# Embedding gather, two feature-interaction layers and a top MLP for a recommender

A Trainium2 kernel in raw Bass, and a series of changes to it. Each change is traced through the code, then its result is given.

The kernel processes 1024 samples as 128 chunks of 8, and `software_pipeline` runs each engine's `step` over them unrolled by six. `gpsimd` gathers embedding rows pair of chunks by pair, and `sync` stores them to `emb_rows` and loads the shifted copies `near`, `far`, `rem_a` and `rem_b`. `gpsimd` and `vector` form the products, `scalar` makes rounded high parts, ReLUs and sums, and `tensor` accumulates both interaction layers in `acc1` and `acc2`. A three-layer MLP over the pooled features and the dense inputs ends the kernel. Every order between engines, and between Pool instructions that need one, comes from semaphore counts written by hand.

## The inputs

The reference program's inputs, by name, type and shape:

~~~text
dense_ctx: float32 [1024, 16]
ids: int32 [1024, 32]
tbl_0: float32 [1250, 64]
tbl_1: float32 [12500, 64]
tbl_2: float32 [12500, 64]
tbl_3: float32 [125000, 64]
tbl_4: float32 [125000, 64]
tbl_5: float32 [12500, 64]
tbl_6: float32 [125000, 64]
tbl_7: float32 [1250, 64]
tbl_8: float32 [1000, 64]
tbl_9: float32 [12500, 64]
tbl_10: float32 [1000, 64]
tbl_11: float32 [12500, 64]
tbl_12: float32 [1250, 64]
tbl_13: float32 [1000, 64]
tbl_14: float32 [12500, 64]
tbl_15: float32 [1250, 64]
tbl_16: float32 [1000, 64]
tbl_17: float32 [12500, 64]
tbl_18: float32 [1000, 64]
tbl_19: float32 [1250, 64]
tbl_20: float32 [1250, 64]
tbl_21: float32 [1000, 64]
tbl_22: float32 [1000, 64]
tbl_23: float32 [12500, 64]
tbl_24: float32 [1000, 64]
tbl_25: float32 [1250, 64]
tbl_26: float32 [1250, 64]
tbl_27: float32 [1250, 64]
tbl_28: float32 [1000, 64]
tbl_29: float32 [1000, 64]
tbl_30: float32 [1000, 64]
tbl_31: float32 [1000, 64]
W_top1: float32 [208, 512]
b_top1: float32 [512]
W_top2: float32 [512, 256]
b_top2: float32 [256]
W_top3: float32 [256, 1]
L0_rec_W1: float32 [128, 1024]
L0_rec_b1: float32 [128]
L0_rec_W2: float32 [128, 2048]
L0_rec_b2: float32 [128]
~~~

## The kernel

This version passes the check below.

~~~python
import concourse.bass as bass
from concourse import mybir
from contextlib import ExitStack
B = 1024
F = 32
D = 64
O = 128
H = 64
DENSE = 16
HID1, HID2 = 512, 256
M1, M2 = HID1 // 128, HID2 // 128
P = 128
CB = 8
N = CB * D
CHUNKS = B // CB
PAIRS = CHUNKS // 2
BT = B // P
GS = P // F
PAIR_GATHERS = 2 * CB // GS
ROW = B * D + 1024
SH = P // F
HALF = F // 2
REM = 2 * HALF
K1 = HALF // SH
K2 = F // SH - K1
A2 = H // F
T_NEAR = A2 * K1
T_SPLIT = T_NEAR + K2
U = 6
def build_dlrm(nc, a):
    fp32 = mybir.dt.float32
    fp32r = mybir.dt.float32r
    i32 = mybir.dt.int32
    ALU = mybir.AluOpType
    ACT = mybir.ActivationFunctionType
    ctx = ExitStack()
    with ctx:
        def sb(name, shape, dt=fp32):
            return ctx.enter_context(nc.sbuf_tensor(name, shape, dt))
        def ps(name, shape):
            return ctx.enter_context(nc.psum_tensor(name, shape, fp32))
        def sem(name):
            return ctx.enter_context(nc.semaphore(name))
        emb = nc.dram_tensor("emb_rows", [2 * F, ROW], fp32, kind="Internal")
        ids_n = sb("ids_n", [PAIRS, GS, PAIR_GATHERS, F], i32)
        ids_f = sb("ids_f", [PAIRS, PAIR_GATHERS, F * GS])
        table_row = sb("table_row", [P, 1])
        idx_all = sb("idx_all", [P, PAIR_GATHERS, PAIRS], i32)
        idx = [sb(f"idx_{s}", [P, PAIR_GATHERS], i32) for s in range(3)]
        gathered = [sb(f"gathered_{s}", [P, PAIR_GATHERS, D]) for s in range(3)]
        ident = sb("ident", [P, P])
        bias1 = sb("bias1", [P, 1])
        bias2 = sb("bias2", [P, 1])
        w1T = sb("w1T", [P, K1, O])
        w1remT = sb("w1remT", [3 * REM, 2, O], fp32r)
        w2T = sb("w2T", [P, K2, O])
        w2hi = sb("w2hi", [P, T_SPLIT, O], fp32r)
        w2lo = sb("w2lo", [P, T_SPLIT, O], fp32r)
        w16hi = sb("w16hi", [P, HALF], fp32r)
        h0 = [sb(f"h0_{s}", [P, N]) for s in range(2)]
        near = [sb(f"near_{s}", [P, K1, N]) for s in range(3)]
        far = [sb(f"far_{s}", [P, K2, N]) for s in range(2)]
        rem_a = sb("rem_a", [REM, N])
        rem_b = sb("rem_b", [REM, N])
        rem_prod = sb("rem_prod", [REM, N])
        rem_parts = sb("rem_parts", [3 * REM, N], fp32r)
        prod1 = sb("prod1", [P, K1, N])
        x1 = sb("x1", [H, N])
        x1rep = sb("x1rep", [P, A2, N])
        pnear = sb("pnear", [P, A2, K1, N])
        pfar = sb("pfar", [P, A2, K2, N])
        phi = sb("phi", [P, T_SPLIT, N], fp32r)
        plo = sb("plo", [P, T_SPLIT, N], fp32r)
        z1 = sb("z1", [P, B])
        z2 = sb("z2", [P, B])
        dense_n = sb("dense_n", [P, BT, DENSE])
        wt1a = sb("wt1a", [P, HID1])
        wt1b = sb("wt1b", [P, HID1])
        wt2 = sb("wt2", [P, HID1 // P, HID2])
        wt3 = sb("wt3", [P, HID2 // P])
        bt1 = sb("bt1", [P, HID1 // P])
        bt2 = sb("bt2", [P, HID2 // P])
        y = sb("y", [1, B])
        acc1 = [ps(f"acc1_{s}", [P, N]) for s in range(2)]
        acc2 = [ps(f"acc2_{s}", [P, N]) for s in range(2)]
        x1p = [ps(f"x1p_{s}", [P, A2 * N]) for s in range(2)]
        tp = [x1p[1][:, h * N:(h + 1) * N] for h in range(2)]
        top_acc = [acc1[0], acc1[1], tp[0], tp[1]]
        w1n = near[2][:, 0:2, :].rearrange("o a n -> o (a n)")
        w1rem = [near[2][:, 2, 3 * REM * u:3 * REM * (u + 1)] for u in range(2)]
        w2n = far[1][:, :, :].rearrange("o a n -> o (a n)")
        w1wide = prod1[:, :, :].rearrange("o a n -> o (a n)")
        w2wide = pnear[:, :, :, :].rearrange("o a k n -> o (a k n)")
        w2staged = pfar[:, 0, :, :]
        w1staged = pfar[:, 1, 0, :]
        hid1 = [pnear[:, 0, :, :], pnear[:, 1, :, :]]
        hid2 = [prod1[:, 2 * h:2 * h + 2, :] for h in range(2)]
        w1_in = sem("w1_in")
        w2_in = sem("w2_in")
        small_in = sem("small_in")
        top_in = sem("top_in")
        ids_in = sem("ids_in")
        ids_float = sem("ids_float")
        ids_turned = sem("ids_turned")
        idx_all_ready = sem("idx_all_ready")
        idx_ready = sem("idx_ready")
        lookups_begun = sem("lookups_begun")
        rows_gathered = [sem(f"rows_gathered_{s}") for s in range(3)]
        emb_stored = sem("emb_stored")
        top_zero = sem("top_zero")
        ident_zero = sem("ident_zero")
        ident_ready = sem("ident_ready")
        w1_step = sem("w1_step")
        w1_staged = sem("w1_staged")
        w1_second = sem("w1_second")
        w2_wide = sem("w2_wide")
        w2_second = sem("w2_second")
        far_staged = sem("far_staged")
        near_staged = sem("near_staged")
        part_hi = sem("part_hi")
        tp_filled = sem("tp_filled")
        tp_copied = sem("tp_copied")
        near_in = [sem(f"near_in_{s}") for s in range(3)]
        far_in = [sem(f"far_in_{s}") for s in range(2)]
        x1rep_in = sem("x1rep_in")
        x1p_ready = sem("x1p_ready")
        rem_in = sem("rem_in")
        rem_prod_ready = sem("rem_prod_ready")
        rem_hi_ready = sem("rem_hi_ready")
        rem_lo_ready = sem("rem_lo_ready")
        stores_begun = sem("stores_begun")
        copies_begun = sem("copies_begun")
        p1_ready = sem("p1_ready")
        pnear_ready = sem("pnear_ready")
        pfar_ready = sem("pfar_ready")
        hi_near_ready = sem("hi_near_ready")
        hi_far_ready = sem("hi_far_ready")
        lo_near_ready = sem("lo_near_ready")
        lo_far_ready = sem("lo_far_ready")
        hi_near_used = sem("hi_near_used")
        far_used = sem("far_used")
        lo_used = sem("lo_used")
        acc1_ready = sem("acc1_ready")
        acc2_ready = sem("acc2_ready")
        x1_ready = sem("x1_ready")
        z1_ready = sem("z1_ready")
        z2_ready = sem("z2_ready")
        dense_placed = sem("dense_placed")
        top_mm = sem("top_mm")
        top_ready = sem("top_ready")
        y_mm = sem("y_mm")
        y_ready = sem("y_ready")
        y_stored = sem("y_stored")
        GATHERS = 16 * PAIR_GATHERS
        STORES = 16 * 2
        LOADS = 16 * (1 + K1)
        SMALL_DMAS = 3
        TOP_DMAS = 7
        def diagonals(wide, shift, row0=0):
            base = wide[:, 64 * row0 + shift:64 * row0 + shift + 1]
            return bass.AP(base.tensor, base.offset, [list(base.ap[0]), [SH, K1], [65, F], [1, SH]])
        def in_tiles(staged):
            return staged.rearrange("o (k i q) -> o k i q", k=K1, i=F)
        def columns(staged):
            return [staged[:, k * P:(k + 1) * P] for k in range(K1)]
        def flat(t):
            return t.rearrange("p k o -> p (k o)")
        W1_TURN = (columns(w1staged), P)
        REM_TURN = (w1rem, 3 * REM)
        FAR_TURNS = [(columns(w2staged[:, h, :]), P) for h in range(A2)]
        NEAR_TURNS = [(columns(w2staged[:, A2 + h, :]), P) for h in range(A2)]
        DENSE_TURNS = [([dense_n[:, 4 * h + t, :] for t in range(4)], DENSE) for h in range(2)]
        N_TURNS = 2 + len(FAR_TURNS) + len(NEAR_TURNS) + len(DENSE_TURNS)
        def software_pipeline(eng, step):
            for c in range(U):
                step(c, 0, c, c)
            turns = CHUNKS // U - 1
            with eng.Fori(1, turns) as turn:
                for u in range(U):
                    step(turn * U + u, turn, u, None)
            for c in range(turns * U, CHUNKS):
                step(c, c // U, c % U, c)
        def within(at, ahead):
            return at is None or at + ahead < CHUNKS
        def begun(at):
            return at is None or at > 0
        block = ctx.enter_context(nc.Block())
        @block.gpsimd
        def _(pool):
            nc.gpsimd.memset(ident[:, :], 0.0).then_inc(ident_zero, 1)
            pool.wait_ge(ident_zero, 1)
            nc.gpsimd.affine_select(out=ident[:, :], in_=ident[:, :], compare_op=ALU.not_equal, fill=1.0,
                                    base=0, pattern=[[-1, P]], channel_multiplier=1).then_inc(ident_ready, 1)
            nc.gpsimd.memset(wt1a[0:H, :], 0.0)
            nc.gpsimd.memset(z1[0:H, :], 0.0).then_inc(top_zero, 1)
            pool.wait_ge(idx_all_ready, 1)
            def place_idx(pair, s):
                nc.gpsimd.tensor_copy(idx[s][:, :].unsqueeze(2), idx_all[:, :, bass.ds(pair, 1)]).then_inc(idx_ready, 1)
                pool.wait_ge(idx_ready, pair + 1)
                pool.sem_inc(lookups_begun, 1)
            def gather(g, s):
                nc.gpsimd.indirect_dma_start(
                    out=gathered[s][:, g, :], out_offset=None, in_=a["tables"],
                    in_offset=bass.IndirectOffsetOnAxis(ap=idx[s][:, g:g + 1], axis=0)).then_inc(rows_gathered[s], 16)
            def remainder_products(pair):
                pool.wait_ge(rem_in, 32 * pair + 32)
                pool.wait_ge(rem_lo_ready, pair)
                nc.gpsimd.tensor_tensor(rem_prod[:, :], rem_a[:, :], rem_b[:, :], ALU.mult).then_inc(rem_prod_ready, 1)
            for pair in range(3):
                place_idx(pair, pair)
                for g in range(PAIR_GATHERS):
                    gather(g, pair)
            def step(c, turn, u, at):
                pair, odd = turn * (U // 2) + u // 2, u % 2
                if within(at, 2):
                    pool.wait_ge(acc1_ready, c + 2)
                    pool.wait_ge(near_in[(u + 2) % 3], LOADS * (turn * (U // 3)) + LOADS * ((u + 2) // 3 + 1))
                    nc.gpsimd.tensor_tensor(prod1[:, :, :], near[(u + 2) % 3][:, :, :],
                                            h0[odd][:, :].unsqueeze(1).to_broadcast([P, K1, N]), ALU.mult
                                            ).then_inc(p1_ready, 1)
                if odd and within(at, 3):
                    remainder_products(pair + 2)
                if not odd and within(at, 2):
                    pool.wait_ge(rem_hi_ready, pair + 2)
                    pool.wait_ge(p1_ready, c + 3)
                    nc.gpsimd.tensor_tensor(rem_parts[2 * REM:3 * REM, :], rem_prod[:, :],
                                            rem_parts[0:REM, :].bitcast(fp32), ALU.subtract).then_inc(rem_lo_ready, 1)
                    pool.wait_ge(rem_lo_ready, pair + 2)
                if within(at, 7 - odd):
                    if not odd:
                        pool.wait_ge(emb_stored, STORES * pair + STORES)
                        place_idx(pair + 3, u // 2)
                    for g in range(2 * odd, 2 * odd + 2):
                        gather(g, u // 2)
            remainder_products(1)
            software_pipeline(pool, step)
        @block.sync
        def _(sp):
            sp.dma_start(ids_n[:, :, :, :], a["ids"].rearrange("(r q g) f -> r q g f", q=GS, g=PAIR_GATHERS)
                         ).then_inc(ids_in, 16)
            sp.dma_start(table_row[:, :], a["table_rows"]).then_inc(ids_in, 16)
            sp.dma_start(w1n, a["L0_rec_W1"]).then_inc(w1_in, 16)
            sp.dma_start(w2n, a["L0_rec_W2"]).then_inc(w2_in, 16)
            sp.dma_start(bias1[:, :], a["L0_rec_b1"].rearrange("(p one) -> p one", one=1)).then_inc(small_in, 16)
            sp.dma_start(bias2[:, :], a["L0_rec_b2"].rearrange("(p one) -> p one", one=1)).then_inc(small_in, 16)
            sp.dma_start(dense_n[:, :, :], a["dense_ctx"].rearrange("(t p) c -> p t c", p=P)).then_inc(small_in, 16)
            def load_near(col, s2, s3):
                sp.dma_start(h0[s2][:, :], bass.AP(emb, col, [[ROW, F], [0, SH], [1, N]])).then_inc(near_in[s3], 16)
                for k in range(K1):
                    src = bass.AP(emb, SH * k * ROW + col, [[ROW, F], [ROW, SH], [1, N]])
                    sp.dma_start(near[s3][:, k, :], src).then_inc(near_in[s3], 16)
            def load_far(col, s):
                for k in range(K2):
                    src = bass.AP(emb, SH * (K1 + k) * ROW + col, [[ROW, F], [ROW, SH], [1, N]])
                    sp.dma_start(far[s][:, k, :], src).then_inc(far_in[s], 16)
            def load_rem(col):
                for t, f0 in ((rem_a, 0), (rem_b, HALF)):
                    src = bass.AP(emb, f0 * ROW + col, [[ROW, HALF], [N, 2], [1, N]])
                    sp.dma_start(t[:, :], src).then_inc(rem_in, 16)
            def replicate_x1():
                for h in range(A2):
                    src = x1[F * h:F * (h + 1), :].unsqueeze(1).to_broadcast([F, SH, N])
                    sp.dma_start(x1rep[:, h, :], src).then_inc(x1rep_in, 16)
            def store_rows(pair, s, fills):
                sp.wait_ge(rows_gathered[s], GATHERS * fills)
                sp.sem_inc(stores_begun, 1)
                for f0 in (0, F):
                    dst = bass.AP(emb, f0 * ROW + pair * (2 * N), [[ROW, F], [PAIR_GATHERS * D, GS], [1, PAIR_GATHERS * D]])
                    sp.dma_start(dst, gathered[s][:, :, :]).then_inc(emb_stored, 16)
            store_rows(0, 0, 1)
            sp.wait_ge(emb_stored, STORES)
            load_rem(0)
            load_near(0, 0, 0)
            load_far(0, 0)
            load_near(N, 1, 1)
            store_rows(1, 1, 1)
            sp.wait_ge(x1_ready, 1)
            replicate_x1()
            sp.wait_ge(w2_wide, 1)
            sp.wait_ge(w2_second, 1)
            load_far(N, 1)
            sp.wait_ge(emb_stored, 2 * STORES)
            sp.wait_ge(rem_prod_ready, 1)
            load_rem(2 * N)
            sp.wait_ge(tp_copied, 2)
            sp.wait_ge(p1_ready, 1)
            load_near(2 * N, 0, 2)
            sp.wait_ge(top_zero, 1)
            sp.dma_start(wt1a[0:DENSE, :], a["W_top1"][2 * O - H:2 * O - H + DENSE, :]).then_inc(top_in, 16)
            sp.dma_start(wt1a[H:P, :], a["W_top1"][0:O - H, :]).then_inc(top_in, 16)
            sp.dma_start(wt1b[:, :], a["W_top1"][O - H:2 * O - H, :]).then_inc(top_in, 16)
            sp.dma_start(wt2[:, :, :], a["W_top2"].rearrange("(k p) n -> p k n", p=P)).then_inc(top_in, 16)
            with nc.allow_non_contiguous_dma(reason="short columns of biases"):
                sp.dma_start(wt3[:, :], a["W_top3"].rearrange("(k p) one -> p (k one)", p=P)).then_inc(top_in, 16)
                sp.dma_start(bt1[:, :], a["b_top1"].rearrange("(k p) -> p k", p=P)).then_inc(top_in, 16)
                sp.dma_start(bt2[:, :], a["b_top2"].rearrange("(k p) -> p k", p=P)).then_inc(top_in, 16)
            def step(c, turn, u, at):
                pair, odd = turn * (U // 2) + u // 2, u % 2
                if within(at, 1):
                    sp.wait_ge(x1_ready, c + 2)
                    sp.sem_inc(copies_begun, 1)
                    sp.wait_ge(x1p_ready, c + 1)
                    replicate_x1()
                if odd and within(at, 3):
                    sp.wait_ge(emb_stored, STORES * pair + 3 * STORES)
                    sp.wait_ge(rem_prod_ready, pair + 2)
                    load_rem((c + 3) * N)
                if within(at, 3):
                    sp.wait_ge(pnear_ready, c + 1)
                    sp.wait_ge(p1_ready, c + 2)
                    load_near((c + 3) * N, 1 - odd, u % 3)
                if within(at, 2):
                    sp.wait_ge(pfar_ready, c + 1)
                    load_far((c + 2) * N, odd)
                if not odd and within(at, 5):
                    store_rows(pair + 2, (u // 2 + 2) % 3, turn + (u // 2 + 2) // 3 + 1)
            software_pipeline(sp, step)
            sp.wait_ge(y_ready, 2)
            sp.dma_start(a["out"].rearrange("b one -> one b"), y[:, :]).then_inc(y_stored, 16)
            sp.wait_ge(y_stored, 16)
        @block.vector
        def _(dve):
            dve.wait_ge(ids_in, 32)
            nc.vector.tensor_copy(ids_f[:, :, :].rearrange("r g (f q) -> r g f q", q=GS),
                                  ids_n[:, :, :, :].rearrange("r q g f -> r g f q")).then_inc(ids_float, 1)
            dve.wait_ge(ids_turned, 1)
            nc.vector.tensor_scalar(idx_all[:, :, :], tp[0][:, 0:PAIR_GATHERS * PAIRS].rearrange(
                "p (g r) -> p g r", g=PAIR_GATHERS), table_row[:, :], None, ALU.add).then_inc(idx_all_ready, 1)
            dve.wait_ge(w1_in, 16)
            w1im = w1n.rearrange("o (i m) -> o i m", i=F)
            w1mi = w1n.rearrange("o (m i) -> o i m", i=F)
            wide1 = w1wide.rearrange("o (i m) -> o i m", m=2 * F)
            nc.vector.tensor_tensor(wide1[:, :, 0:F], w1im, w1mi, ALU.add)
            nc.vector.tensor_tensor(wide1[:, :, F:2 * F], w1im, w1mi, ALU.add)
            for u in range(2):
                last = nc.vector.memset(w1rem[u], 0.0)
            last.then_inc(w1_step, 1)
            dve.wait_ge(w1_step, 1)
            nc.vector.tensor_copy(w1wide[:, 0:65 * (F - 1) + 1:65], w1n[:, 0:(F + 1) * (F - 1) + 1:F + 1]).then_inc(w1_step, 1)
            w16 = w1wide[:, HALF:HALF + 65 * (HALF - 1) + 1:65]
            nc.vector.tensor_copy(w16hi[:, :], w16).then_inc(w1_step, 1)
            dve.wait_ge(w1_step, 3)
            nc.vector.tensor_copy(in_tiles(w1staged), diagonals(w1wide, 0)).then_inc(w1_staged, 1)
            for u in range(2):
                hi0, lo1, hi2 = (w1rem[u][:, b * REM + u:(b + 1) * REM:2] for b in range(3))
                nc.vector.tensor_copy(hi0, w16hi[:, :].bitcast(fp32))
                nc.vector.tensor_tensor(lo1, w16, w16hi[:, :].bitcast(fp32), ALU.subtract)
                last = nc.vector.tensor_copy(hi2, w16hi[:, :].bitcast(fp32))
            last.then_inc(w1_second, 1)
            dve.wait_ge(w2_in, 16)
            wide2 = w2wide.rearrange("o (h m) -> o h m", m=2 * F)
            nc.vector.tensor_copy(wide2[:, :, 0:F], w2n.rearrange("o (h m) -> o h m", m=F)).then_inc(w2_wide, 1)
            dve.wait_ge(w2_wide, 1)
            dve.wait_ge(w2_second, 1)
            for h in range(A2):
                last = nc.vector.tensor_copy(in_tiles(w2staged[:, h, :]), diagonals(w2wide, SH * K1, F * h))
            last.then_inc(far_staged, 1)
            dve.wait_ge(tp_filled, 1)
            nc.vector.tensor_copy(flat(w1T[:, :, :]), tp[0][:, 0:K1 * P]).then_inc(tp_copied, 1)
            dve.wait_ge(tp_filled, 2)
            nc.vector.tensor_copy(flat(w1remT[:, :, :]), tp[1][0:3 * REM, 0:2 * P]).then_inc(tp_copied, 1)
            dve.wait_ge(tp_filled, 3)
            nc.vector.tensor_copy(flat(w2T[:, :, :]), tp[0][:, :]).then_inc(tp_copied, 1)
            for h in range(T_SPLIT // K1):
                hi, lo = (flat(w[:, K1 * h:K1 * (h + 1), :]) for w in (w2hi, w2lo))
                dve.wait_ge(tp_filled, 4 + h)
                nc.vector.tensor_copy(hi, tp[1 - h % 2][:, :]).then_inc(part_hi, 1)
                dve.wait_ge(part_hi, h + 1)
                nc.vector.tensor_tensor(lo, tp[1 - h % 2][:, :], hi.bitcast(fp32), ALU.subtract).then_inc(tp_copied, 1)
            dve.wait_ge(top_zero, 1)
            for h in range(2):
                dve.wait_ge(tp_filled, 7 + h)
                last = nc.vector.tensor_copy(z1[0:DENSE, h * N:(h + 1) * N], tp[h][0:DENSE, :])
                last.then_inc(tp_copied, 1)
            last = None
            def products1(s):
                dve.wait_ge(near_in[s], LOADS)
                nc.vector.tensor_tensor(prod1[:, :, :], near[s][:, :, :],
                                        h0[s][:, :].unsqueeze(1).to_broadcast([P, K1, N]), ALU.mult).then_inc(p1_ready, 1)
            dve.wait_ge(rem_in, 32)
            nc.vector.tensor_tensor(rem_prod[:, :], rem_a[:, :], rem_b[:, :], ALU.mult).then_inc(rem_prod_ready, 1)
            dve.wait_ge(rem_hi_ready, 1)
            nc.vector.tensor_tensor(rem_parts[2 * REM:3 * REM, :], rem_prod[:, :],
                                    rem_parts[0:REM, :].bitcast(fp32), ALU.subtract).then_inc(rem_lo_ready, 1)
            products1(0)
            dve.wait_ge(acc1_ready, 1)
            products1(1)
            def products2(out, h0part, s, k):
                return nc.vector.tensor_tensor(
                    out, h0part.unsqueeze(1).to_broadcast([P, A2, k, N]),
                    x1p[s][:, :].rearrange("p (a n) -> p a n", a=A2).unsqueeze(2).to_broadcast([P, A2, k, N]), ALU.mult)
            def low(parts, whole):
                return nc.vector.tensor_tensor(plo[:, parts, :], whole.rearrange("p a k n -> p (a k) n"),
                                               phi[:, parts, :].bitcast(fp32), ALU.subtract)
            def step(c, turn, u, at):
                odd = u % 2
                dve.wait_ge(x1p_ready, c + 1)
                dve.wait_ge(near_in[u % 3], LOADS * (turn * (U // 3)) + LOADS * (u // 3 + 1))
                if begun(at):
                    dve.wait_ge(lo_near_ready, c)
                products2(pnear[:, :, :, :], near[u % 3][:, :, :], odd, K1).then_inc(pnear_ready, 1)
                dve.wait_ge(far_in[odd], 16 * K2 * (turn * (U // 2)) + 16 * K2 * (u // 2 + 1))
                if begun(at):
                    dve.wait_ge(lo_far_ready, c)
                    dve.wait_ge(far_used, c)
                products2(pfar[:, :, :, :], far[odd][:, :, :], odd, K2).then_inc(pfar_ready, 1)
                dve.wait_ge(hi_near_ready, c + 1)
                if begun(at):
                    dve.wait_ge(lo_used, c)
                low(slice(0, T_NEAR), pnear[:, :, :, :]).then_inc(lo_near_ready, 1)
                dve.wait_ge(hi_far_ready, c + 1)
                low(slice(T_NEAR, T_SPLIT), pfar[:, 0:1, :, :]).then_inc(lo_far_ready, 1)
            software_pipeline(dve, step)
        @block.tensor
        def _(pe):
            pe.wait_ge(ident_ready, 1)
            pe.wait_ge(ids_float, 1)
            for g in range(PAIR_GATHERS):
                mm = nc.tensor.transpose(tp[0][:, g * PAIRS:(g + 1) * PAIRS], ids_f[:, g, :],
                                         ident[0:PAIRS, 0:PAIRS])
            mm.then_inc(ids_turned, 1)
            pe.wait_ge(idx_all_ready, 1)
            def turn(n, sources, rows):
                if n >= 2:
                    pe.wait_ge(tp_copied, n - 1)
                for k, src in enumerate(sources):
                    mm = nc.tensor.transpose(tp[n % 2][0:rows, k * P:(k + 1) * P], src, ident[:, :])
                mm.then_inc(tp_filled, 1)
            pe.wait_ge(w1_staged, 1)
            turn(0, *W1_TURN)
            pe.wait_ge(w1_second, 1)
            turn(1, *REM_TURN)
            pe.wait_ge(far_staged, 1)
            turn(2, *FAR_TURNS[1])
            pe.wait_ge(near_staged, 1)
            for h in range(A2):
                turn(3 + h, *NEAR_TURNS[h])
            turn(5, *FAR_TURNS[0])
            pe.wait_ge(small_in, 16 * SMALL_DMAS)
            for h in range(2):
                turn(6 + h, *DENSE_TURNS[h])
            def layer1(s):
                for k in range(K1):
                    nc.tensor.matmul(acc1[s][:, :], w1T[:, k, :], prod1[:, k, :], start=(k == 0), stop=False)
                nc.tensor.matmul(acc1[s][:, :], w1remT[:, s, :], rem_parts[:, :],
                                 start=False, stop=True).then_inc(acc1_ready, 1)
            def high(s, parts):
                for t in parts:
                    nc.tensor.matmul(acc2[s][:, :], w2lo[:, t, :], phi[:, t, :], start=(t == 0), stop=False)
                    mm = nc.tensor.matmul(acc2[s][:, :], w2hi[:, t, :], phi[:, t, :], start=False, stop=(t == T_SPLIT - 1))
                return mm
            def low(s, parts):
                for t in parts:
                    mm = nc.tensor.matmul(acc2[s][:, :], w2hi[:, t, :], plo[:, t, :], start=False, stop=False)
                return mm
            def whole(s):
                for k in range(K2):
                    mm = nc.tensor.matmul(acc2[s][:, :], w2T[:, k, :], pfar[:, 1, k, :], start=False, stop=False)
                return mm
            pe.wait_ge(rem_lo_ready, 1)
            for c in range(2):
                pe.wait_ge(p1_ready, c + 1)
                layer1(c)
            def step(c, turn, u, at):
                pair, odd = turn * (U // 2) + u // 2, u % 2
                pe.wait_ge(hi_near_ready, c + 1)
                if at is None or at >= 2:
                    pe.wait_ge(z2_ready, c - 1)
                high(odd, range(0, T_NEAR)).then_inc(hi_near_used, 1)
                if within(at, 2):
                    pe.wait_ge(p1_ready, c + 3)
                    pe.wait_ge(rem_lo_ready, pair + 2)
                    pe.wait_ge(z1_ready, c + 1)
                    layer1(odd)
                pe.wait_ge(pfar_ready, c + 1)
                whole(odd).then_inc(far_used, 1)
                pe.wait_ge(lo_near_ready, c + 1)
                low(odd, range(0, T_NEAR))
                pe.wait_ge(lo_far_ready, c + 1)
                low(odd, range(T_NEAR, T_SPLIT)).then_inc(lo_used, 1)
                pe.wait_ge(hi_far_ready, c + 1)
                high(odd, range(T_NEAR, T_SPLIT)).then_inc(acc2_ready, 1)
            software_pipeline(pe, step)
            pe.wait_ge(top_in, 16 * TOP_DMAS)
            pe.wait_ge(tp_copied, N_TURNS)
            pe.wait_ge(z1_ready, CHUNKS)
            for h in range(2):
                cols = slice(h * N, (h + 1) * N)
                pe.wait_ge(z2_ready, (h + 1) * CHUNKS // 2)
                for m in range(M1):
                    n, mc = h * M1 + m, slice(m * P, (m + 1) * P)
                    if n >= len(top_acc):
                        pe.wait_ge(top_ready, n - len(top_acc) + 1)
                    acc = top_acc[n % len(top_acc)]
                    nc.tensor.matmul(acc[:, :], wt1a[:, mc], z1[:, cols], start=True, stop=False)
                    nc.tensor.matmul(acc[:, :], wt1b[:, mc], z2[:, cols], start=False, stop=True).then_inc(top_mm, 1)
            for h in range(2):
                for m in range(M2):
                    n = 2 * M1 + h * M2 + m
                    pe.wait_ge(top_ready, max((h + 1) * M1, n - len(top_acc) + 1))
                    for k in range(M1):
                        mm = nc.tensor.matmul(top_acc[n % len(top_acc)][:, :], wt2[:, k, m * P:(m + 1) * P],
                                              hid1[h][:, k, :], start=(k == 0), stop=(k == M1 - 1))
                    mm.then_inc(top_mm, 1)
            for h in range(2):
                pe.wait_ge(top_ready, 2 * M1 + (h + 1) * M2)
                for k in range(M2):
                    mm = nc.tensor.matmul(acc2[h][0:1, :], wt3[:, k:k + 1], hid2[h][:, k, :],
                                          start=(k == 0), stop=(k == M2 - 1))
                mm.then_inc(y_mm, 1)
        @block.scalar
        def _(act):
            def relu_sums(acc, bias, rows, z, c, ready):
                for b in range(CB):
                    cols = slice(b * D, (b + 1) * D)
                    ins = nc.scalar.activation(acc[rows, cols], acc[rows, cols], ACT.Relu, bias=bias[rows, :],
                                               accum_out=z[rows, bass.ds(c * CB + b, 1)])
                ins.then_inc(ready, 1)
            def hidden1(s):
                nc.scalar.activation(x1[:, :], acc1[s][0:H, :], ACT.Relu, bias=bias1[0:H, :]).then_inc(x1_ready, 1)
            def direct1(c, s):
                relu_sums(acc1[s], bias1, slice(H, P), z1, c, z1_ready)
            def direct2(c, s):
                act.wait_ge(acc2_ready, c + 1)
                relu_sums(acc2[s], bias2, slice(0, P), z2, c, z2_ready)
            def remainder_hi(pair):
                act.wait_ge(rem_prod_ready, pair + 1)
                nc.scalar.copy(rem_parts[0:REM, :], rem_prod[:, :])
                nc.scalar.copy(rem_parts[REM:2 * REM, :], rem_prod[:, :]).then_inc(rem_hi_ready, 1)
            act.wait_ge(ident_ready, 1)
            nc.scalar.activation(y[0:1, 0:1], ident[0:1, 0:1], ACT.Relu)
            act.wait_ge(w2_in, 16)
            nc.scalar.copy(w2wide.rearrange("o (h m) -> o h m", m=2 * F)[:, :, F:2 * F],
                           w2n.rearrange("o (h m) -> o h m", m=F)).then_inc(w2_second, 1)
            act.wait_ge(w2_second, 1)
            act.wait_ge(w2_wide, 1)
            for h in range(A2):
                last = nc.scalar.copy(in_tiles(w2staged[:, A2 + h, :]), diagonals(w2wide, 0, F * h))
            last.then_inc(near_staged, 1)
            remainder_hi(0)
            act.wait_ge(small_in, 16 * SMALL_DMAS)
            act.wait_ge(acc1_ready, 1)
            hidden1(0)
            direct1(0, 0)
            def copy_x1rep(s):
                nc.scalar.copy(x1p[s][:, :], x1rep[:, :, :].rearrange("p a n -> p (a n)")).then_inc(x1p_ready, 1)
            act.wait_ge(x1rep_in, 16 * A2)
            copy_x1rep(0)
            def step(c, turn, u, at):
                pair, odd = turn * (U // 2) + u // 2, u % 2
                if within(at, 1):
                    act.wait_ge(acc1_ready, c + 2)
                    act.wait_ge(x1rep_in, 16 * A2 * c + 16 * A2)
                    hidden1(1 - odd)
                if not odd and within(at, 2):
                    remainder_hi(pair + 1)
                act.wait_ge(pnear_ready, c + 1)
                if begun(at):
                    act.wait_ge(hi_near_used, c)
                nc.scalar.copy(phi[:, 0:T_NEAR, :], pnear[:, :, :, :].rearrange("p a k n -> p (a k) n")).then_inc(hi_near_ready, 1)
                if within(at, 1):
                    act.wait_ge(x1rep_in, 16 * A2 * c + 32 * A2)
                    if begun(at):
                        act.wait_ge(pfar_ready, c)
                    else:
                        act.wait_ge(tp_copied, N_TURNS)
                    copy_x1rep(1 - odd)
                act.wait_ge(pfar_ready, c + 1)
                if begun(at):
                    act.wait_ge(acc2_ready, c)
                nc.scalar.copy(phi[:, T_NEAR:T_SPLIT, :], pfar[:, 0, :, :]).then_inc(hi_far_ready, 1)
                if begun(at):
                    direct2(c - 1, 1 - odd)
                if within(at, 1):
                    direct1(c + 1, 1 - odd)
            software_pipeline(act, step)
            direct2(CHUNKS - 1, 1)
            act.wait_ge(top_in, 16 * TOP_DMAS)
            for layer, (ms, bias, hid) in enumerate(((M1, bt1, hid1), (M2, bt2, hid2))):
                for h in range(2):
                    for m in range(ms):
                        n = layer * 2 * M1 + h * ms + m
                        act.wait_ge(top_mm, n + 1)
                        nc.scalar.activation(hid[h][:, m, :], top_acc[n % len(top_acc)][:, :], ACT.Relu,
                                             bias=bias[:, m:m + 1]).then_inc(top_ready, 1)
            for h in range(2):
                act.wait_ge(y_mm, h + 1)
                nc.scalar.copy(y[0:1, h * N:(h + 1) * N], acc2[h][0:1, :]).then_inc(y_ready, 1)
def kernel(**inputs):
    import numpy as _np
    import concourse.bacc as _bacc
    from concourse import mybir as _mybir
    from concourse.bass_utils import run_bass_kernel_spmd as _run
    nc = _bacc.Bacc("TRN2", target_bir_lowering=False, num_devices=1)
    tables = [_np.asarray(inputs.pop(f"tbl_{f}")) for f in range(F)]
    first_row = _np.cumsum([0] + [t.shape[0] for t in tables[:-1]])
    inputs["tables"] = _np.concatenate(tables, axis=0)
    inputs["table_rows"] = _np.repeat(first_row.astype(_np.float32), GS)[:, None]
    arrays, aps = {}, {}
    for name, value in inputs.items():
        v = _np.ascontiguousarray(value)
        arrays[f"in_{name}"] = v
        aps[name] = nc.dram_tensor(f"in_{name}", v.shape, _mybir.dt.from_np(v.dtype), kind="ExternalInput").ap()
    aps["out"] = nc.dram_tensor("out_y", (B, 1), _mybir.dt.float32, kind="ExternalOutput").ap()
    build_dlrm(nc, aps)
    r = _run(nc, [arrays], core_ids=[0])
    return r.results[0]["out_y"]
~~~

## The check

Each version is built for the chip and then run in the instruction-level simulator with its race detector on. The run must end, and the outputs must be finite and agree with the reference within bounds. A version can fail by a data race (a PSUM bank conflict among them), a semaphore race, a deadlock, NaN or inf, wrong values, a read of memory that it has not written, or a refusal by the build. The simulator fills memory that was never written with NaN and refuses most reads of bytes that still belong to an earlier tile.

## Change 1, to the kernel above

~~~diff
--- before.py
+++ after.py
@@ -105,7 +105,7 @@
         idx_all_ready = sem("idx_all_ready")
         idx_ready = sem("idx_ready")
         lookups_begun = sem("lookups_begun")
-        rows_gathered = [sem(f"rows_gathered_{s}") for s in range(3)]
+        rows_gathered = sem("rows_gathered")
         emb_stored = sem("emb_stored")
         top_zero = sem("top_zero")
         ident_zero = sem("ident_zero")
@@ -201,38 +201,33 @@
             def gather(g, s):
                 nc.gpsimd.indirect_dma_start(
                     out=gathered[s][:, g, :], out_offset=None, in_=a["tables"],
-                    in_offset=bass.IndirectOffsetOnAxis(ap=idx[s][:, g:g + 1], axis=0)).then_inc(rows_gathered[s], 16)
-            def remainder_products(pair):
-                pool.wait_ge(rem_in, 32 * pair + 32)
-                pool.wait_ge(rem_lo_ready, pair)
-                nc.gpsimd.tensor_tensor(rem_prod[:, :], rem_a[:, :], rem_b[:, :], ALU.mult).then_inc(rem_prod_ready, 1)
+                    in_offset=bass.IndirectOffsetOnAxis(ap=idx[s][:, g:g + 1], axis=0)).then_inc(rows_gathered, 16)
             for pair in range(3):
                 place_idx(pair, pair)
                 for g in range(PAIR_GATHERS):
                     gather(g, pair)
             def step(c, turn, u, at):
                 pair, odd = turn * (U // 2) + u // 2, u % 2
+                if not odd and within(at, 2):
+                    pool.wait_ge(rem_in, 32 * pair + 64)
+                    pool.wait_ge(rem_lo_ready, pair + 1)
+                    nc.gpsimd.tensor_tensor(rem_prod[:, :], rem_a[:, :], rem_b[:, :], ALU.mult).then_inc(rem_prod_ready, 1)
                 if within(at, 2):
                     pool.wait_ge(acc1_ready, c + 2)
                     pool.wait_ge(near_in[(u + 2) % 3], LOADS * (turn * (U // 3)) + LOADS * ((u + 2) // 3 + 1))
                     nc.gpsimd.tensor_tensor(prod1[:, :, :], near[(u + 2) % 3][:, :, :],
                                             h0[odd][:, :].unsqueeze(1).to_broadcast([P, K1, N]), ALU.mult
                                             ).then_inc(p1_ready, 1)
-                if odd and within(at, 3):
-                    remainder_products(pair + 2)
                 if not odd and within(at, 2):
                     pool.wait_ge(rem_hi_ready, pair + 2)
-                    pool.wait_ge(p1_ready, c + 3)
                     nc.gpsimd.tensor_tensor(rem_parts[2 * REM:3 * REM, :], rem_prod[:, :],
                                             rem_parts[0:REM, :].bitcast(fp32), ALU.subtract).then_inc(rem_lo_ready, 1)
-                    pool.wait_ge(rem_lo_ready, pair + 2)
                 if within(at, 7 - odd):
                     if not odd:
                         pool.wait_ge(emb_stored, STORES * pair + STORES)
                         place_idx(pair + 3, u // 2)
                     for g in range(2 * odd, 2 * odd + 2):
                         gather(g, u // 2)
-            remainder_products(1)
             software_pipeline(pool, step)
         @block.sync
         def _(sp):
@@ -261,19 +256,19 @@
                 for h in range(A2):
                     src = x1[F * h:F * (h + 1), :].unsqueeze(1).to_broadcast([F, SH, N])
                     sp.dma_start(x1rep[:, h, :], src).then_inc(x1rep_in, 16)
-            def store_rows(pair, s, fills):
-                sp.wait_ge(rows_gathered[s], GATHERS * fills)
+            def store_rows(pair, s):
+                sp.wait_ge(rows_gathered, GATHERS * pair + GATHERS)
                 sp.sem_inc(stores_begun, 1)
                 for f0 in (0, F):
                     dst = bass.AP(emb, f0 * ROW + pair * (2 * N), [[ROW, F], [PAIR_GATHERS * D, GS], [1, PAIR_GATHERS * D]])
                     sp.dma_start(dst, gathered[s][:, :, :]).then_inc(emb_stored, 16)
-            store_rows(0, 0, 1)
+            store_rows(0, 0)
             sp.wait_ge(emb_stored, STORES)
             load_rem(0)
             load_near(0, 0, 0)
             load_far(0, 0)
             load_near(N, 1, 1)
-            store_rows(1, 1, 1)
+            store_rows(1, 1)
             sp.wait_ge(x1_ready, 1)
             replicate_x1()
             sp.wait_ge(w2_wide, 1)
@@ -313,7 +308,7 @@
                     sp.wait_ge(pfar_ready, c + 1)
                     load_far((c + 2) * N, odd)
                 if not odd and within(at, 5):
-                    store_rows(pair + 2, (u // 2 + 2) % 3, turn + (u // 2 + 2) // 3 + 1)
+                    store_rows(pair + 2, (u // 2 + 2) % 3)
             software_pipeline(sp, step)
             sp.wait_ge(y_ready, 2)
             sp.dma_start(a["out"].rearrange("b one -> one b"), y[:, :]).then_inc(y_stored, 16)
~~~

The change merges the `rows_gathered` semaphores into one, moves the `rem_prod` multiply into even `step` calls, and drops Pool's waits on `p1_ready` and `rem_lo_ready` around the subtraction. Two things are to be checked: whether the subtraction's accesses to `rem_prod` and `rem_parts` stay ordered by the remaining waits, and whether `rows_gathered` at `GATHERS * pair + GATHERS` means all that pair's gathers have landed.

`rem_hi_ready` reaches `pair + 2` only after `remainder_hi(pair + 1)`, which waited for `rem_prod_ready`, so the subtraction reads a finished `rem_prod`. `acc1_ready` at `c + 2` ends both `layer1` reads of the old `rem_parts`, and the next multiply waits for `rem_lo_ready`. The bytes are ordered. A fault remains: without the `p1_ready` wait, Q7 cores 4 and 5 may still be writing `prod1` on partitions 64 to 95 while cores 0 and 1 write `rem_parts` there.

That arises in `step` 0, after `store_rows(0, 0)`, which precedes every load from `emb`. `GATHERS` is 16 * 4 = 64, so that call waits for 64. Pool issues four gathers for each of pairs 0, 1 and 2 without awaiting any. The Trainium skill's page "DMA: Bandwidth & Descriptors" says that a DMA's 16 increments come from engines finishing independently, and that DMAs in flight on one semaphore can fill each other's count. Pair 1's increments can complete the 64 while pair 0 is still landing, and unfinished rows of `gathered[0]` are stored.

Verdict: it fails with a semaphore race.

Result: the version failed with a semaphore race.

~~~text
SemaphoreRace: SP (I-401) waits for semaphore $110 rows_gathered >= 64, which can be met by Pool (I-65) (incremented it to 16), Pool (I-68) (incremented it to 32), Pool (I-71) (incremented it to 48), Pool (I-74) (incremented it to 64) and also by Pool (I-80) (incremented it to 80), Pool (I-83) (incremented it to 96), Pool (I-86) (incremented it to 112), Pool (I-89) (incremented it to 128): on hardware the wait may pass after either.
~~~

## Change 2, to the kernel above

~~~diff
--- before.py
+++ after.py
@@ -202,24 +202,22 @@
                 nc.gpsimd.indirect_dma_start(
                     out=gathered[s][:, g, :], out_offset=None, in_=a["tables"],
                     in_offset=bass.IndirectOffsetOnAxis(ap=idx[s][:, g:g + 1], axis=0)).then_inc(rows_gathered[s], 16)
-            def remainder_products(pair):
-                pool.wait_ge(rem_in, 32 * pair + 32)
-                pool.wait_ge(rem_lo_ready, pair)
-                nc.gpsimd.tensor_tensor(rem_prod[:, :], rem_a[:, :], rem_b[:, :], ALU.mult).then_inc(rem_prod_ready, 1)
             for pair in range(3):
                 place_idx(pair, pair)
                 for g in range(PAIR_GATHERS):
                     gather(g, pair)
             def step(c, turn, u, at):
                 pair, odd = turn * (U // 2) + u // 2, u % 2
+                if not odd and within(at, 2):
+                    pool.wait_ge(rem_in, 32 * pair + 64)
+                    pool.wait_ge(rem_lo_ready, pair + 1)
+                    nc.gpsimd.tensor_tensor(rem_prod[:, :], rem_a[:, :], rem_b[:, :], ALU.mult).then_inc(rem_prod_ready, 1)
                 if within(at, 2):
                     pool.wait_ge(acc1_ready, c + 2)
                     pool.wait_ge(near_in[(u + 2) % 3], LOADS * (turn * (U // 3)) + LOADS * ((u + 2) // 3 + 1))
                     nc.gpsimd.tensor_tensor(prod1[:, :, :], near[(u + 2) % 3][:, :, :],
                                             h0[odd][:, :].unsqueeze(1).to_broadcast([P, K1, N]), ALU.mult
                                             ).then_inc(p1_ready, 1)
-                if odd and within(at, 3):
-                    remainder_products(pair + 2)
                 if not odd and within(at, 2):
                     pool.wait_ge(rem_hi_ready, pair + 2)
                     pool.wait_ge(p1_ready, c + 3)
@@ -232,7 +230,6 @@
                         place_idx(pair + 3, u // 2)
                     for g in range(2 * odd, 2 * odd + 2):
                         gather(g, u // 2)
-            remainder_products(1)
             software_pipeline(pool, step)
         @block.sync
         def _(sp):
@@ -298,7 +295,6 @@
                 pair, odd = turn * (U // 2) + u // 2, u % 2
                 if within(at, 1):
                     sp.wait_ge(x1_ready, c + 2)
-                    sp.sem_inc(copies_begun, 1)
                     sp.wait_ge(x1p_ready, c + 1)
                     replicate_x1()
                 if odd and within(at, 3):
~~~

The change replaces `remainder_products` with a multiply at the start of even `step` calls on `pool`, and drops the `copies_begun` increment on `sp`. Two things are to be checked: whether the `rem_in`, `rem_prod_ready`, `rem_hi_ready` and `rem_lo_ready` waits can all be met in the new order, and whether `replicate_x1` stays ordered after the `x1_ready` and `x1p_ready` counts it needs.

Each `load_rem` adds 32 to `rem_in`, and `sp` issues two before its loop, so `step` 0's wait for 64 is met. `vector` supplies `rem_lo_ready` 1, and the multiply raises `rem_prod_ready` to 2. That releases `remainder_hi(1)`, `rem_hi_ready` becomes 2, and the subtraction in the same `step` raises `rem_lo_ready` to 2.

In `step` 1 `sp` needs `x1_ready` 3, which rests on `p1_ready` 3 and `rem_lo_ready` 2 from Pool's `step` 0, and `rem_prod_ready` 2. It then loads again, giving the 96 that Pool's `step` 2 awaits. The last multiply, at c = 124, asks for 32 * 62 + 64 = 2048, exactly the 64 loads issued. `rem_lo_ready` at `pair + 1` also protects the old product.

`replicate_x1` reads `x1` and overwrites `x1rep`. `x1_ready` at `c + 2` means `hidden1` wrote chunk c + 1, and `x1p_ready` at `c + 1` means `copy_x1rep` has read chunk c. Both waits remain. `copies_begun` is named by no wait, so dropping its increment removes no order.

Verdict: it passes the check.

Result: the version passed the check.

## Change 3, to the kernel above

~~~diff
--- before.py
+++ after.py
@@ -232,7 +232,6 @@
                         place_idx(pair + 3, u // 2)
                     for g in range(2 * odd, 2 * odd + 2):
                         gather(g, u // 2)
-            remainder_products(1)
             software_pipeline(pool, step)
         @block.sync
         def _(sp):
~~~

The change removes the call `remainder_products(1)` that stood before `software_pipeline(pool, step)`, and leaves the calls inside `step` as they were. Two things are to be checked: whether every count of `rem_prod_ready` awaited by `sp` and `remainder_hi` is produced without waiting on its own consumer, and whether `rem_prod` holds the intended pair's product at each `rem_parts` subtraction.

`vector` raises `rem_prod_ready` to 1 with pair 0's product. `remainder_products(1)` made count 2; the remaining calls sit under `if odd and within(at, 3):`, so the first is `remainder_products(2)` in Pool's `step` 1. In `step` 0 `scalar` runs `hidden1(1)`, then `remainder_hi(1)`, which waits for `rem_prod_ready` at 2. `rem_hi_ready` is raised to 2 only after that wait.

Pool's `step` 0 issues the `prod1` multiply and then waits for `rem_hi_ready` at 2. So Pool waits for `scalar`, `scalar` waits for a multiply, and that multiply stands behind Pool's wait. `scalar` is also stopped ahead of its copy into `phi`, so `hi_near_ready` stays 0, and `vector` and `tensor` stop at 1 in their `step` 0. `sp` cannot pass `x1_ready` 3 in `step` 1, so it never reaches its own wait for `rem_prod_ready` 2.

At the `step` 0 subtraction `rem_prod` would have to hold pair 1, but it holds pair 0. The subtraction is never issued, because the circle closes first.

Verdict: it deadlocks.

Result: the version deadlocked.

~~~text
DeadlockException: Deadlock detected!
simulate(): machine quiescent with 42 timeline(s) still parked — deadlock:
  core 0 I-109: parked on SemWait { wait: SyncWait { sync_type: semaphore, id: 136, ant_name: Some("rem_hi_ready"), wait_mode: sem_ge_imm, wait_value: Some(2), wait_reg: None }, receive_overhead_ns: 8 }
  core 0 I-1184: parked on SemWait { wait: SyncWait { sync_type: semaphore, id: 143, ant_name: Some("hi_near_ready"), wait_mode: sem_ge_imm, wait_value: Some(1), wait_reg: None }, receive_overhead_ns: 7 }
  core 0 I-1186: parked on DeviceAcquire { device: Engine { engine: DVE, component: WAIT_STAGE }, role: OTHER, parts: DeviceParts { mask: 65535, mode: 0 } }
  core 0 I-1189: parked on DeviceAcquire { device: Engine { engine: DVE, component: WAIT_STAGE }, role: OTHER, parts: DeviceParts { mask: 65535, mode: 0 } }
[cut]
~~~

## Change 4, on top of change 2

~~~diff
--- before.py
+++ after.py
@@ -220,10 +220,8 @@
                                             ).then_inc(p1_ready, 1)
                 if not odd and within(at, 2):
                     pool.wait_ge(rem_hi_ready, pair + 2)
-                    pool.wait_ge(p1_ready, c + 3)
                     nc.gpsimd.tensor_tensor(rem_parts[2 * REM:3 * REM, :], rem_prod[:, :],
                                             rem_parts[0:REM, :].bitcast(fp32), ALU.subtract).then_inc(rem_lo_ready, 1)
-                    pool.wait_ge(rem_lo_ready, pair + 2)
                 if within(at, 7 - odd):
                     if not odd:
                         pool.wait_ge(emb_stored, STORES * pair + STORES)
@@ -295,6 +293,7 @@
                 pair, odd = turn * (U // 2) + u // 2, u % 2
                 if within(at, 1):
                     sp.wait_ge(x1_ready, c + 2)
+                    sp.sem_inc(copies_begun, 1)
                     sp.wait_ge(x1p_ready, c + 1)
                     replicate_x1()
                 if odd and within(at, 3):
~~~

The change drops Pool's `p1_ready` wait before the `rem_parts` subtraction and its `rem_lo_ready` wait after it, and restores the `copies_begun` increment on `sp`. Two things are to be checked: whether the subtraction sees the finished `rem_prod` and overwrites `rem_parts` only after `layer1` has read it, and whether the next `rem_prod` multiply starts only after the subtraction has read the old product.

In `step` 0 the multiply raises `rem_prod_ready` to 2, `remainder_hi(1)` waits for that, and the subtraction waits for `rem_hi_ready` 2, so it reads a finished `rem_prod`. `acc1_ready` at 2 was awaited earlier in the `step`, so both `layer1` reads of the old `rem_parts` are over. The next multiply, in `step` 2, waits for `rem_lo_ready` 2, which that subtraction raises. Both places hold, and `copies_begun` has no waiter.

What decides lies between Pool's own instructions. The `prod1` multiply covers 128 partitions, so Q7 core 4 writes 64 to 79. The subtraction reads partitions 0 to 31 and writes 64 to 95, so core 0, whose share is read from 0 to 15, writes 64 to 79. The Trainium skill's "GPSIMD Engine Reference" says that a core starts the next instruction once its own share is done. `rem_hi_ready` 2 rests on the earlier multiply and says nothing of `p1_ready` 3, so core 0 can write there while core 4 still does. The bytes differ, but two cores writing the same 16 partitions at once is itself a hazard.

The dropped `rem_lo_ready` wait leaves the same clash with the copy in `place_idx(3, 0)`, which comes later.

Verdict: it fails with a data race.

Result: the version failed with a data race.

~~~text
RaceCondition: Serialization hazard (Pool instruction with Q7 core 4 writing SBUF partitions 64-79 then Pool instruction with Q7 core 0 writing SBUF partitions 64-79): the earlier instruction is Pool instruction #26 and engine Pool is only synchronized with Pool instructions through #25 when the current instruction issues; two Q7 cores both reading, or both writing, the same 16 SBUF partitions at the same time can corrupt data and hang the Pool engine (seen on trn2 hardware). Make the Pool engine wait for the earlier instruction's completion before it issues the current one.
Earlier instruction:
I-110 :  PL TensorTensor wait:S[near_in_2]>=80 out=[dt.float32@prod1_set:[[2048, 128], [1, 2048]]] in=[dt.float32@near_2_set:[[2048, 128], [1, 2048]], dt.float32@h0_0_set:[[512, 128], [0, 4], [1, 512]]] op=AluOpType.mult  update:S[p1_ready]++1
[cut]
~~~
